# A change to a kernel

A Trainium2 kernel in raw Bass. Each change is traced through the code before it is run; then its result is given, and at the end why.

## The inputs

From the reference program:

~~~python
kernel_name = 'mk_vit_tower_d1_tok_img1024_r4_2ecd1b'
~~~

The reference program's inputs, by name, type and shape:

~~~text
x: float32 [32, 96, 96, 3]
L0_tok_W_proj: float32 [256, 768]
L0_tok_b_proj: float32 [256]
L0_tok_pos_emb: float32 [36, 256]
L0_attn_Wq: float32 [256, 256]
L0_attn_Wk: float32 [256, 256]
L0_attn_Wv: float32 [256, 256]
L0_attn_Wo: float32 [256, 256]
L0_ffn_gate_w: float32 [8, 256]
L0_ffn_w1: float32 [8, 256, 704]
L0_ffn_w2: float32 [8, 704, 256]
L0_ffn_w3: float32 [8, 256, 704]
L0_ffn_sw1: float32 [256, 384]
L0_ffn_sw2: float32 [384, 256]
L0_ffn_sw3: float32 [256, 384]
~~~

## The kernel

This version passes the check below. Parts that the changes do not touch are left out, as marked.

~~~python
from contextlib import ExitStack
import concourse.bass as bass
from concourse import mybir
F32 = mybir.dt.float32
F16 = mybir.dt.float16
I32 = mybir.dt.int32
U32 = mybir.dt.uint32
ALU = mybir.AluOpType
ACT = mybir.ActivationFunctionType
AX = mybir.AxisListType
P = 128
IMAGES, SIDE, CH, PATCH = 32, 96, 3, 16
PER_SIDE = SIDE // PATCH
SEQ = PER_SIDE * PER_SIDE
TOK = IMAGES * SEQ
D = 256
DC = D // P
PD = PATCH * PATCH * CH
PDC = PD // P
RUN = PATCH * CH
TILES = TOK // P
HEADS, HD = 16, 16
VW = 32
GIMG = 3
GT = GIMG * SEQ
GROUPS = -(-IMAGES // GIMG)
GPAD = GROUPS * GT
E, HID, SHID = 8, 704, 384
HALF = HID // 2
HC = -(-HID // P)
HLAST = HID - (HC - 1) * P
SHC = SHID // P
BLOCKS = (2 * TOK + E * (P - 1)) // P
SLOTS = BLOCKS * P
W1, W3, W2, WEXP = 0, DC * HID, 2 * DC * HID, 2 * DC * HID + HC * D
ROW = D + E + 1
SW = 2 * DC * SHID + SHC * D
STAGE = 3 * D
LATE_CHUNKS = ((), (0,), (1, 2), (3, 4), (5, 6), (7, 8), (9, 10), (11,), ())
WS, XS, HS = 256.0, 256.0, 16.0
PS, AS = 64.0, 64.0
QSCALE = HD ** -0.5 * AS / (XS * WS)
LN_EPS = 1e-5
ATT_EPS = 1e-6
def vit_moe(nc, x, w_proj, b_proj, pos_emb, wq, wk, wv, wo, gate_w, w1, w2, w3, sw1, sw2, sw3, out):
    ctx = ExitStack()
    with ctx:
        def sb(name, shape, dt=F32):
            return ctx.enter_context(nc.sbuf_tensor(name, shape, dt))
        def sem(name):
            return ctx.enter_context(nc.semaphore(name))
        slots_x = nc.dram_tensor("slots_x", [SLOTS, ROW], F32, kind="Internal").ap()
        acc = nc.dram_tensor("acc", [TOK + P, D], F32, kind="Internal").ap()
# ... lines 54 to 73 left out
        hres = sb("hres", [P, TILES, D])
        xh2 = sb("xh2", [P, TILES, ROW])
        ob = sb("ob", [P, 3 * PD])
        pxT = ob[:, 0:2 * PD].bitcast(F16).rearrange("p (s h q) -> p s h q", s=2, h=2)
# ... lines 78 to 95 left out
        stage_late = fw[:, o - 2 * D - HC * P // 2:o - 2 * D - HC * P // 2 + STAGE]
        assert 3 * ROW >= STAGE and o - 2 * D - HC * P // 2 >= PDC * D + 4 * D
        assert o - 2 * D - HC * P // 2 + STAGE <= PDC * D + 7 * D
        ident = sb("ident", [P, P])
# ... lines 100 to 115 left out
        def over(n):
            v = ob[:, small[0]:small[0] + n]
            small[0] += n
            assert small[0] <= 3 * PD
            return v
        def te(n=TILES):
            return over(n * E).rearrange("p (t e) -> p t e", e=E)
# ... lines 123 to 136 left out
        onehot = over(BLOCKS * E).rearrange("p (b e) -> p b e", e=E)
        meta = sb("meta", [P, BLOCKS, E + 1])
        wts = sb("wts", [P, BLOCKS])
        slot = sb("slot", [P, 2, TILES], I32)
        blk = sb("blk", [P, BLOCKS], I32)
        bank = [ctx.enter_context(nc.psum_tensor(f"bank{i}", [P, 512], F32)) for i in range(8)]
        OP = (5, 6, 7)
        S = {}
        def s(name):
            if name not in S:
                S[name] = sem(name)
            return S[name]
        for n in ("wproj_in w_in gate_in bias_in pos_in px_in0 px_in1 px_in2 stage_in0 stage_in1 stage_in2 w_scaled w_hi w_lo zero_done "
                  "pool_step ident_s consts w_tr fw_hi fw_lo gateT_s px_tr px_hi px_lo h_mm h_res st ag sd rs xh x_tr x_hi x_lo "
                  "qk_mm qk_hi qk_lo v_mm v_ev s_mm sq a_rdy o_mm o_raw o_turn o_z o_r o_n oT_mm oT_hi oT_lo pad_z "
                  "op_mm op_res st2 ag2 sd2 rs2 xh2_s x2_tr x2_f x2_hi x2_lo lg_mm rt ex_s pre_mm sel_s slot_s blk_s "
                  "g_mm g_act g_mul g_tr g_hi g_lo y_mm y_add scat x_in0 x_in1 bx_tr bx_hi bx_lo bg0 bg1 ba0 ba1 bm meta_in "
                  "stage_z tok_i bh_tr bh_hi bh_lo by_mm by_ev acc_init acc_add out_s pb_add").split():
            s(n)
# ... lines 156 to 159 left out
        def load_patches(eng, G, W):
            for w in range(2):
                c = (2 * W + w) * RUN
                eng.dma_start(px[64 * w:64 * w + 64, W, :].rearrange("p (a r) -> p a r", a=PATCH),
                              xv[G, :, :, c:c + RUN]).then_inc(s(f"px_in{W}"), 16)
        def expert_chunk(e, c):
            if c < 4:
                w, k = (w1, w3)[c // 2], c % 2
                return c * HID, HID, [(P, 1, 0, HID, w[bass.ds(e, 1), k * P:(k + 1) * P, :].rearrange("e p n -> p e n"))]
            rows = w2[bass.ds(e, 1)]
            if c == 4:
                return W2, 3 * D, [(P, 3, 0, 3 * D, rows[:, 0:3 * P, :].rearrange("e (k p) n -> p (e k) n", p=P))]
            return W2 + 3 * D, 3 * D, [
                (P, 2, 0, 2 * D, rows[:, 3 * P:5 * P, :].rearrange("e (k p) n -> p (e k) n", p=P)),
                (HLAST, 1, 2 * D, 3 * D, rows[:, 5 * P:HID, :].rearrange("e p n -> p e n"))]
        def shared_chunk(c):
            if c < 2:
                return c * DC * SHID, DC * SHID, [(P, DC, 0, DC * SHID, (sw1, sw3)[c].rearrange("(k p) n -> p k n", p=P))]
            k0, k1 = ((0, 2), (2, 3))[c - 2]
            return (2 * DC * SHID + k0 * D, (k1 - k0) * D,
                    [(P, k1 - k0, 0, (k1 - k0) * D, sw2[k0 * P:k1 * P, :].rearrange("(k p) n -> p k n", p=P))])
        def arrived(e, c):
            late = (32, 16, 16)[c % 3] if isinstance(e, int) and e >= 6 else 0
            return e * 32 + c // 3 * 16 + 16 + late if c % 3 < 2 else e * 48 + c // 3 * 32 + 16 + late
        def staged(c, late):
            return (stage[:, 0], stage[:, 1], stage_late if late else stage_early)[c % 3]
        def is_late(e):
            return isinstance(e, int) and e >= 6
        def load_chunk(eng, c, late, pieces, split):
            if split is not None:
                eng.wait_ge(s("w_lo"), split)
            for parts, k, lo, hi, src in pieces:
                eng.dma_start(staged(c, late)[0:parts, lo:hi].rearrange("p (k n) -> p k n", k=k),
                              src).then_inc(s(f"stage_in{c % 3}"), 16)
        def load_expert_chunk(eng, e, c):
            split = e * 6 + c - 2 + (4 if is_late(e) else 0)
            if isinstance(e, int) and e == 0 and c < 3:
                split = None
            elif isinstance(e, int) and e == 6 and c < 3:
                split = (40, 38, 39)[c]
            load_chunk(eng, c, is_late(e), expert_chunk(e, c)[2], split)
        def split_hi(act, dst, size, c, late, count):
            act.wait_ge(s(f"stage_in{c % 3}"), count)
            nc.scalar.activation(dst, staged(c, late)[:, 0:size], ACT.Copy, scale=WS).then_inc(s("w_hi"), 1)
        def split_lo_pool(pool, dst, hi, size, c, n):
            pool.wait_ge(s("w_hi"), n + 1)
            nc.gpsimd.tensor_scalar(staged(c, True)[:, 0:size], staged(c, True)[:, 0:size], WS, None,
                                    ALU.mult).then_inc(s("w_scaled"), 1)
            pool.wait_ge(s("w_scaled"), n - 35)
            nc.gpsimd.tensor_tensor(dst, staged(c, True)[:, 0:size], hi, ALU.subtract).then_inc(s("w_lo"), 1)
        def split_lo(dve, dst, hi, size, c, late, n):
            dve.wait_ge(s("w_hi"), n + 1)
            nc.vector.scalar_tensor_tensor(dst, staged(c, late)[:, 0:size], WS, hi, ALU.mult, ALU.subtract).then_inc(s("w_lo"), 1)
        def expert_at(e, half, off, size):
            return experts[:, bass.ds(e * (2 * WEXP) + (half * WEXP + off), size)]
        def expert_hi(act, e, c):
            off, size, _ = expert_chunk(e, c)
            split_hi(act, expert_at(e, 0, off, size), size, c, is_late(e), arrived(e, c))
        def expert_lo(dve, e, c):
            off, size, _ = expert_chunk(e, c)
            split_lo(dve, expert_at(e, 1, off, size), expert_at(e, 0, off, size), size, c, is_late(e),
                     e * 6 + c + (4 if is_late(e) else 0))
        def shared_hi(act, c):
            off, size, _ = shared_chunk(c)
            split_hi(act, shared_w[:, 0, off:off + size], size, c, True,
                     (6 * 48 if c % 3 == 2 else 6 * 32) + 16 * (c // 3) + 16)
        def shared_lo(pool, c):
            off, size, _ = shared_chunk(c)
            split_lo_pool(pool, shared_w[:, 1, off:off + size], shared_w[:, 0, off:off + size], size, c, 36 + c)
        def x1_at(half, c, T):
            return x1T[:, half, c, 0:TOK].rearrange("p (j t w) -> p t w j", t=TILES, w=2)[:, T]
        def turned_o(c, nj):
            return bank[7][:, c * GT:(c + 1) * GT].rearrange("p (j q) -> p q j", j=6)[:, :, 0:nj]
        @block.sync
        def _(sp):
            for W in range(3):
                load_patches(sp, 0, W)
            for T in range(3, TILES):
                sp.wait_ge(s("px_tr"), T - 2)
                load_patches(sp, T // 3, T % 3)
            sp.wait_ge(s("stage_z"), 1)
            for c in range(6):
                load_expert_chunk(sp, 0, c)
            with sp.Fori(1, 5) as e:
                for c in range(6):
                    load_expert_chunk(sp, e, c)
            for c in range(6):
                load_expert_chunk(sp, 5, c)
            for c in range(4):
                if c == 2:
                    sp.wait_ge(s("v_mm"), GROUPS)
                load_chunk(sp, c, True, shared_chunk(c)[2], 34 + c)
            for e in range(6, 8):
                for c in range(6):
                    load_expert_chunk(sp, e, c)
            sp.wait_ge(s("scat"), 16 * 2 * TILES)
            sp.dma_start(meta[:, :, :], slots_x.rearrange("(b p) d -> p b d", p=P)[:, :, D:ROW]).then_inc(s("meta_in"), 16)
            def load(b, a):
                sp.dma_start(xblk[:, a, :], slots_x[bass.ds(b * P, P), 0:D]).then_inc(s(f"x_in{a}"), 16)
            load(0, 0)
            load(1, 1)
            with sp.Fori(0, (BLOCKS - 3) // 2) as i:
                for a in (0, 1):
                    sp.wait_ge(s("bx_tr"), 2 * i + a + 1)
                    load(2 * i + a + 2, a)
            sp.wait_ge(s("bx_tr"), BLOCKS - 2)
            load(BLOCKS - 1, 0)
            sp.wait_ge(s("acc_add"), 16 * BLOCKS)
            sp.dma_start(outv, acc[0:TOK, :]).then_inc(s("out_s"), 16)
            sp.wait_ge(s("out_s"), 16)
        @block.gpsimd
        def _(pool):
            n = [0]
            def step(ins):
                n[0] += 1
                ins.then_inc(s("pool_step"), 1)
                pool.wait_ge(s("pool_step"), n[0])
            step(nc.gpsimd.memset(ident[:, :], 0.0))
            nc.gpsimd.affine_select(out=ident[:, :], in_=ident[:, :], compare_op=ALU.not_equal, fill=1.0,
                                    base=0, pattern=[[-1, P]], channel_multiplier=1).then_inc(s("ident_s"), 1)
            for w in range(2):
                for b in range(2):
                    pool.dma_start(hres[64 * w + b:64 * w + 64:2, :, :],
                                   pos_emb[18 * b + w:18 * b + 18:2, :].unsqueeze(0).to_broadcast([32, TILES, D])
                                   ).then_inc(s("pos_in"), 16)
            nc.gpsimd.memset(tri[:, :], 1.0)
            nc.gpsimd.memset(ones[:, :], 1.0)
            nc.gpsimd.memset(one[:, :], 1.0)
            nc.gpsimd.memset(eps[:, :], LN_EPS)
            nc.gpsimd.memset(even[:, :], 0.0)
            nc.gpsimd.memset(odd[:, :], QSCALE)
            step(nc.gpsimd.memset(amask[:, :], 1.0))
            step(nc.gpsimd.affine_select(out=tri[:, :], in_=tri[:, :], compare_op=ALU.is_gt, fill=0.0,
                                         base=0, pattern=[[1, P]], channel_multiplier=-1))
            for r in range(4):
                step(nc.gpsimd.memset(even[32 * r:32 * r + HD, :], QSCALE))
                step(nc.gpsimd.memset(odd[32 * r:32 * r + HD, :], 0.0))
            step(nc.gpsimd.affine_select(out=amask[0:GT, :], in_=amask[0:GT, :], compare_op=ALU.is_ge, fill=0.0,
                                         base=0, pattern=[[1, GT]], channel_multiplier=-1))
            nc.gpsimd.affine_select(out=amask[0:GT, :].rearrange("p (i q) -> p i q", i=GIMG),
                                    in_=amask[0:GT, :].rearrange("p (i q) -> p i q", i=GIMG),
                                    compare_op=ALU.is_ge, fill=0.0, base=0,
                                    pattern=[[-SEQ, GIMG], [0, SEQ]], channel_multiplier=1).then_inc(s("consts"), 1)
            pool.wait_ge(s("consts"), 1)
            nc.gpsimd.memset(stage_early[HLAST:P, 2 * D:], 0.0).then_inc(s("stage_z"), 1)
            pool.wait_ge(s("stage_z"), 1)
            nc.gpsimd.memset(x1T[:, :, :, TOK:GPAD], 0.0).then_inc(s("pad_z"), 1)
            step(nc.gpsimd.memset(vaug[:, :, :, HD:VW], 0.0))
            nc.gpsimd.memset(vaug[:, :, :, HD:HD + 1], 1.0).then_inc(s("pad_z"), 1)
            for e in range(E):
                nc.gpsimd.memset(rank[:, e:e + 1], float(E - e))
            for t in range(TILES):
                nc.gpsimd.memset(thr[:, t:t + 1], float(P * t))
            for b in range(BLOCKS):
                nc.gpsimd.memset(bidx[:, b:b + 1], float(b))
            nc.gpsimd.iota(tokid[:, :], pattern=[[2, TILES]], base=0, channel_multiplier=18).then_inc(s("tok_i"), 1)
            pool.wait_ge(s("pos_in"), 16 * 4)
            pool.wait_ge(s("bias_in"), 16)
            for T in range(0, TILES, 3):
                nc.gpsimd.tensor_tensor(hres[:, T:T + 3, :], hres[:, T:T + 3, :],
                                        bias_b.unsqueeze(1).to_broadcast([P, 3, D]), ALU.add).then_inc(s("pb_add"), 1)
            pool.wait_ge(s("w_tr"), 6)
            step(nc.gpsimd.memset(xh2[:, 0:3, :], 0.0))
            step(nc.gpsimd.iota(xh2[:, 0:3, ROW - 1:ROW].bitcast(I32), pattern=[[0, 3], [0, 1]], base=TOK,
                                channel_multiplier=1))
            sv = slots_x.rearrange("(n p) d -> p n d", p=P)
            for i, a in enumerate(range(0, BLOCKS, 3)):
                k = min(3, BLOCKS - a)
                pool.wait_ge(s("s_mm"), 4 * (i + 1))
                pool.dma_start(sv[:, a:a + k, :], xh2[:, 0:k, :]).then_inc(s("zero_done"), 16)
            pool.dma_start(acc[TOK:TOK + P, :], xh2[:, 0, 0:D]).then_inc(s("zero_done"), 16)
            pool.wait_ge(s("w_lo"), 36)
            for c in range(4):
                shared_lo(pool, c)
            pool.wait_ge(s("slot_s"), 1)
            pool.wait_ge(s("zero_done"), 16 * (-(-BLOCKS // 3) + 1))
            for T in range(TILES):
                for k in range(2):
                    pool.indirect_dma_start(slots_x, bass.IndirectOffsetOnAxis(slot[:, k, T:T + 1], 0),
                                            xh2[:, T, :], None).then_inc(s("scat"), 16)
            pool.wait_ge(s("acc_init"), 32 * TILES)
            pool.wait_ge(s("meta_in"), 16)
            for b in range(BLOCKS):
                if b:
                    pool.wait_ge(s("acc_add"), 16 * b)
                pool.wait_ge(s("by_ev"), b + 1)
                pool.indirect_dma_start(acc, bass.IndirectOffsetOnAxis(meta[:, b, E:E + 1].bitcast(I32), 0),
                                        ysb[:, b % 2, :], None, compute_op=ALU.add).then_inc(s("acc_add"), 16)
        @block.scalar
        def _(act):
            act.dma_start(wproj_nat, w_proj.rearrange("(c p) d -> p c d", p=P)).then_inc(s("wproj_in"), 16)
            act.dma_start(bias_b, b_proj.unsqueeze(0).to_broadcast([P, D])).then_inc(s("bias_in"), 16)
            for m, w in enumerate((wq, wk, wv, wo)):
                act.dma_start(w_nat[:, m], w.rearrange("(c p) d -> p c d", p=P)).then_inc(s("w_in"), 16)
            act.dma_start(gnat, gate_w).then_inc(s("gate_in"), 16)
            act.wait_ge(s("w_tr"), 1)
# ... lines 356 to 358 left out
            def w_hi(m):
                act.wait_ge(s("w_tr"), m + 2)
                nc.scalar.activation(wT[:, 0, m], bank[7][:, :], ACT.Copy, scale=WS).then_inc(s("fw_hi"), 1)
            def px_hi(T):
                act.wait_ge(s("px_tr"), T + 1)
                b = 2 * (T % 2)
                nc.scalar.activation(pxT[:, T % 2, 0, 0:512], bank[b][:, :], ACT.Copy, scale=PS).then_inc(s("px_hi"), 1)
                nc.scalar.activation(pxT[:, T % 2, 0, 512:PD], bank[b + 1][:, 0:D], ACT.Copy, scale=PS).then_inc(s("px_hi"), 1)
            def x_hi(T):
                act.wait_ge(s("x_tr"), T + 1)
                for c in range(DC):
                    ins = nc.scalar.activation(x1_at(0, c, T), bank[6][:, c * P:(c + 1) * P].rearrange("p (w j) -> p w j", w=2),
                                               ACT.Copy, scale=XS)
                ins.then_inc(s("x_hi"), 1)
            def std_dev(T, sfx):
                act.wait_ge(s("ag" + sfx), T + 1)
                nc.scalar.activation(std[:, T:T + 1], mv[:, T, 1:2], ACT.Sqrt, bias=eps[:, :]).then_inc(s("sd" + sfx), 1)
# ... lines 376 to 391 left out
            def v_ev(g, a):
                act.wait_ge(s("v_mm"), g + 1)
                nc.scalar.activation(vaug[0:GT, a, :, 0:HD], bank[1][0:GT, 0:D].rearrange("p (h d) -> p h d", h=HEADS),
                                     ACT.Copy, scale=1 / (XS * WS)).then_inc(s("v_ev"), 1)
            def qk_hi(g, a):
                act.wait_ge(s("qk_mm"), g + 1)
                b = bank[0][:, 0:4 * GT].rearrange("p (m q) -> p m q", m=4)
                nc.scalar.activation(qk[:, a, 0, 0:2, :], b[:, 0:2, :], ACT.Copy, scale=even[:, :])
                nc.scalar.activation(qk[:, a, 0, 2:4, :], b[:, 0:2, :], ACT.Copy, scale=odd[:, :])
                nc.scalar.activation(qk[:, a, 0, 4:6, :], b[:, 2:4, :], ACT.Copy,
                                     scale=AS / (XS * WS)).then_inc(s("qk_hi"), 1)
            def squares(g, a):
                for r in range(4):
                    act.wait_ge(s("s_mm"), 4 * g + r + 1)
                    nc.scalar.activation(probs[0:GT, a, 4 * r:4 * r + 4, :],
                                         bank[2 + r][0:GT, 0:4 * GT].rearrange("p (h q) -> p h q", h=4),
                                         ACT.Square, bias=one[0:GT, :], scale=1 / (AS * AS)).then_inc(s("sq"), 1)
            def oT_hi(g, nj):
                act.wait_ge(s("oT_mm"), g + 1)
                for c in range(DC):
                    ins = nc.scalar.activation(oT[:, 0, c, :, bass.ds(6 * g, nj)], turned_o(c, nj), ACT.Copy, scale=AS)
                ins.then_inc(s("oT_hi"), 1)
            def o_evict(g):
                act.wait_ge(s("o_mm"), g + 1)
                if not (isinstance(g, int) and g == 0):
                    act.wait_ge(s("o_turn"), g)
                nc.scalar.copy(oraw, bank[6][:, 0:4 * GT].rearrange("p (i q) -> p i q", i=4)).then_inc(s("o_raw"), 1)
# ... lines 419 to 452 left out
            def x2_ev(T):
                act.wait_ge(s("x2_tr"), T + 1)
                if T >= 2:
                    act.wait_ge(s("lg_mm"), T - 1)
                b = bank[2 + T % 2][:, 0:D]
                nc.scalar.copy(x2f[:, T % 2].rearrange("p c q -> p (c q)"), b).then_inc(s("x2_f"), 1)
                nc.scalar.activation(x2T[:, T, 0].rearrange("p c q -> p (c q)"), b, ACT.Copy,
                                     scale=XS).then_inc(s("x2_hi"), 1)
# ... lines 461 to 470 left out
            def g_act(T):
                act.wait_ge(s("g_mm"), T + 1)
                if T:
                    act.wait_ge(s("g_mul"), T)
                nc.scalar.activation(gate[:, 0:SHID], bank[2 * (T % 2)][:, 0:SHID], ACT.Silu,
                                     scale=1 / (XS * WS)).then_inc(s("g_act"), 1)
            def g_hi(T):
                act.wait_ge(s("g_tr"), T + 1)
                nc.scalar.activation(shid[:, 0].rearrange("p c q -> p (c q)"), bank[6][:, 0:SHID],
                                     ACT.Copy, scale=HS).then_inc(s("g_hi"), 1)
            def acc_init(T):
                act.wait_ge(s("y_add"), T + 1)
                for w in range(2):
                    act.dma_start(accv[T, w], hres[64 * w:64 * w + 64, T, :]).then_inc(s("acc_init"), 16)
            def bx_hi(b):
                act.wait_ge(s("bx_tr"), b + 1)
                nc.scalar.activation(xT[:, 0].rearrange("p c q -> p (c q)"), bank[7][:, 0:D], ACT.Copy,
                                     scale=XS).then_inc(s("bx_hi"), 1)
# ... lines 489 to 500 left out
            def silu(b):
                for i in range(2):
                    act.wait_ge(s(f"bg{i}"), b + 1)
                    nc.scalar.activation(gate[:, i * HALF:(i + 1) * HALF], bank[2 * i][:, 0:HALF], ACT.Silu,
                                         scale=1 / (XS * WS)).then_inc(s(f"ba{i}"), 1)
            def h_hi(b):
                act.wait_ge(s("bh_tr"), b + 1)
                nc.scalar.activation(hidT[:, 0, 0:4, :].rearrange("p c q -> p (c q)"), bank[4][:, :], ACT.Copy,
                                     scale=HS).then_inc(s("bh_hi"), 1)
                nc.scalar.activation(hidT[:, 0, 4, :], bank[5][:, 0:P], ACT.Copy, scale=HS)
                nc.scalar.activation(hidT[0:HLAST, 0, 5, :], bank[5][0:HLAST, P:2 * P], ACT.Copy,
                                     scale=HS).then_inc(s("bh_hi"), 1)
# ... lines 513 to 519 left out
        def _(dve):
            v = nc.vector
            for i in range(3):
                dve.wait_ge(s("fw_hi"), i + 1)
                v.scalar_tensor_tensor(wprojT[:, 1, i * 512:(i + 1) * 512], bank[4 + i][:, :], WS,
                                       wprojT[:, 0, i * 512:(i + 1) * 512], ALU.mult, ALU.subtract).then_inc(s("fw_lo"), 1)
            def w_lo(m):
                dve.wait_ge(s("fw_hi"), m + 4)
                v.scalar_tensor_tensor(wT[:, 1, m], bank[7][:, :], WS, wT[:, 0, m], ALU.mult,
                                       ALU.subtract).then_inc(s("fw_lo"), 1)
            def px_lo(T, i):
                c0, c1 = ((0, 512), (512, PD))[i]
                b = bank[2 * (T % 2) + i]
                dve.wait_ge(s("px_hi"), 2 * T + i + 1)
                v.scalar_tensor_tensor(pxT[:, T % 2, 1, c0:c1], b[:, 0:c1 - c0], PS, pxT[:, T % 2, 0, c0:c1],
                                       ALU.mult, ALU.subtract).then_inc(s("px_lo"), 1)
            def ln_res(T, res, mm, psum, scale):
                dve.wait_ge(s(mm), T + 1)
                v.scalar_tensor_tensor(hres[:, T, :], psum, scale, hres[:, T, :], ALU.mult, ALU.add).then_inc(s(res), 1)
            def ln_stats(T, sfx, res):
                dve.wait_ge(s(res), T + 1)
                v.bn_stats(stats[:, T, :], hres[:, T, :]).then_inc(s("st" + sfx), 1)
            def ln_moments(T, sfx):
                dve.wait_ge(s("st" + sfx), T + 1)
                v.bn_aggr(mv[:, T, :], stats[:, T, :]).then_inc(s("ag" + sfx), 1)
            def ln_rstd(T, sfx):
                dve.wait_ge(s("sd" + sfx), T + 1)
                v.reciprocal(rstd[:, T:T + 1], std[:, T:T + 1]).then_inc(s("rs" + sfx), 1)
            def ln_apply(T, sfx, xh, dst):
                dve.wait_ge(s("rs" + sfx), T + 1)
                v.tensor_scalar(dst, hres[:, T, :], mv[:, T, 0:1], rstd[:, T:T + 1], ALU.subtract,
                                ALU.mult).then_inc(s(xh), 1)
            def x_lo(T, c):
                dve.wait_ge(s("x_hi"), T + 1)
                v.scalar_tensor_tensor(x1_at(1, c, T), bank[6][:, c * P:(c + 1) * P].rearrange("p (w j) -> p w j", w=2),
                                       XS, x1_at(0, c, T), ALU.mult, ALU.subtract).then_inc(s("x_lo"), 1)
# ... lines 556 to 558 left out
            def patch_res(T):
                if T % 3 == 0:
                    dve.wait_ge(s("pb_add"), T // 3 + 1)
                ln_res(T, "h_res", "h_mm", bank[4 + T % 2][:, 0:D], 1 / (PS * WS))
# ... lines 563 to 565 left out
            for T in range(TILES):
# ... lines 567 to 573 left out
                if T < 4:
                    w_lo(T)
                if T + 1 < TILES:
                    patch_res(T + 1)
# ... lines 578 to 584 left out
            def qk_lo(g, a):
                dve.wait_ge(s("qk_hi"), g + 1)
                b = bank[0][:, 0:4 * GT].rearrange("p (m q) -> p m q", m=4)
                for m, scale in enumerate((even[:, :], odd[:, :], AS / (XS * WS))):
                    ins = v.scalar_tensor_tensor(qk[:, a, 1, 2 * m:2 * m + 2, :], b[:, 2 * (m // 2):2 * (m // 2) + 2, :],
                                                 scale, qk[:, a, 0, 2 * m:2 * m + 2, :], ALU.mult, ALU.subtract)
                ins.then_inc(s("qk_lo"), 1)
            def oT_lo(g, nj):
                dve.wait_ge(s("oT_hi"), g + 1)
                for c in range(DC):
                    at = [oT[:, h, c, :, bass.ds(6 * g, nj)] for h in range(2)]
                    ins = v.scalar_tensor_tensor(at[1], turned_o(c, nj), AS, at[0], ALU.mult, ALU.subtract)
                ins.then_inc(s("oT_lo"), 1)
            def masked(g, a):
                for r in range(4):
                    dve.wait_ge(s("sq"), 4 * g + r + 1)
                    pr = probs[0:GT, a, 4 * r:4 * r + 4, :]
                    v.scalar_tensor_tensor(pr, pr, 1.0, amask[0:GT, :].unsqueeze(1).to_broadcast([GT, 4, GT]),
                                           ALU.add, ALU.mult).then_inc(s("a_rdy"), 1)
            def o_norm(g, a):
                dve.wait_ge(s("o_turn"), g + 1)
                ov = bank[7][0:GT, :].rearrange("p (h d) -> p h d", h=HEADS)
                v.tensor_scalar(zz[0:GT, a, :], ov[:, :, HD], 2 * ATT_EPS, None, ALU.add).then_inc(s("o_z"), 1)
                dve.wait_ge(s("o_z"), g + 1)
                v.reciprocal(rz[0:GT, a, :], zz[0:GT, a, :]).then_inc(s("o_r"), 1)
                dve.wait_ge(s("o_r"), g + 1)
                v.tensor_tensor(onorm[0:GT, a, :].rearrange("p (h d) -> p h d", h=HEADS), ov[:, :, 0:HD],
                                rz[0:GT, a, :].unsqueeze(2).to_broadcast([GT, HEADS, HD]), ALU.mult).then_inc(s("o_n"), 1)
# ... lines 613 to 645 left out
            dve.wait_ge(s("tok_i"), 2)
            def x2_lo(T):
                dve.wait_ge(s("x2_hi"), T + 1)
                v.scalar_tensor_tensor(x2T[:, T, 1].rearrange("p c q -> p (c q)"), bank[2 + T % 2][:, 0:D], XS,
                                       x2T[:, T, 0].rearrange("p c q -> p (c q)"), ALU.mult,
                                       ALU.subtract).then_inc(s("x2_lo"), 1)
            def attended_res(T):
                ln_res(T, "op_res", "op_mm", bank[OP[T % 3]][:, 0:D], 1 / (AS * WS))
# ... lines 654 to 656 left out
            for T in range(TILES):
# ... lines 658 to 663 left out
                if T:
                    x2_lo(T - 1)
                if T + 1 < TILES:
                    ln_moments(T + 1, "2")
                if T < 2:
                    expert_lo(dve, 5, 4 + T)
            x2_lo(TILES - 1)
            n = [0]
            def step(ins):
                n[0] += 1
                ins.then_inc(s("rt"), 1)
                dve.wait_ge(s("rt"), n[0])
            def bc(col):
                return col.unsqueeze(2).to_broadcast([P, TILES, E])
# ... lines 678 to 681 left out
                step(v.tensor_reduce(lmax, lg, AX.X, ALU.max))
                step(v.tensor_tensor(ldiff, lg, bc(lmax), ALU.subtract))
                dve.wait_ge(s("ex_s"), 1)
                step(v.tensor_reduce(esum, ex, AX.X, ALU.add))
                step(v.reciprocal(rsum, esum))
                step(v.tensor_tensor(score, ex, bc(rsum), ALU.mult))
                step(v.tensor_reduce(w_1, score, AX.X, ALU.max))
                step(v.tensor_tensor(eq1, score, bc(w_1), ALU.is_equal))
                step(v.tensor_tensor(cand1, eq1, rank[:, :].unsqueeze(1).to_broadcast([P, TILES, E]), ALU.mult))
                step(v.tensor_reduce(best1, cand1, AX.X, ALU.max))
                step(v.tensor_tensor(sel1, cand1, bc(best1), ALU.is_equal))
                step(v.scalar_tensor_tensor(score2, sel1, -2.0, score, ALU.mult, ALU.add))
                step(v.tensor_reduce(w_2, score2, AX.X, ALU.max))
                step(v.tensor_tensor(eq2, score2, bc(w_2), ALU.is_equal))
                step(v.tensor_tensor(cand2, eq2, rank[:, :].unsqueeze(1).to_broadcast([P, TILES, E]), ALU.mult))
                step(v.tensor_reduce(best2, cand2, AX.X, ALU.max))
                step(v.tensor_tensor(sel2, cand2, bc(best2), ALU.is_equal))
                v.tensor_tensor(sel, sel1, sel2, ALU.add).then_inc(s("sel_s"), 1)
            def slot_weights():
                v.tensor_copy(xh2[:, :, ROW - 1].bitcast(I32), tokid[:, :])
                v.tensor_tensor(xh2[:, :, D:D + E], score, sel1, ALU.mult).then_inc(s("rt"), 1)
                n[0] += 1
                dve.wait_ge(s("rt"), n[0])
                step(v.tensor_tensor(ps1, score, sel2, ALU.mult))
                step(v.tensor_tensor(xh2[:, :, D:D + E], xh2[:, :, D:D + E], ps1, ALU.add))
            def count_tokens():
                v.memset(tsum[0][:, 0:8, :], 0.0)
                v.memset(tsum[1][:, 0:8, :], 0.0)
                v.memset(csum[0][:, 0:8], 0.0)
                v.memset(csum[1][:, 0:8], 0.0)
                dve.wait_ge(s("pre_mm"), 1)
                step(v.tensor_copy(tsum[0][:, 8:, :], bank[5][:, P:P + TILES * E].rearrange("p (t e) -> p t e", e=E)))
                for i, d in enumerate((1, 2, 4, 8)):
                    was, now = tsum[i % 2], tsum[1 - i % 2]
                    step(v.tensor_tensor(now[:, 8:, :], was[:, 8:, :], was[:, 8 - d:8 - d + TILES, :], ALU.add))
                step(v.tensor_tensor(cmp_n, incl[:, 7 + TILES, :].unsqueeze(2).to_broadcast([P, E, TILES]),
                                     thr[:, :].unsqueeze(1).to_broadcast([P, E, TILES]), ALU.is_gt))
                step(v.tensor_reduce(csum[0][:, 8:], cmp_n, AX.X, ALU.add))
                for i, d in enumerate((1, 2, 4)):
                    was, now = csum[i % 2], csum[1 - i % 2]
                    step(v.tensor_tensor(now[:, 8:], was[:, 8:], was[:, 8 - d:8 - d + E], ALU.add))
            def place_tokens():
                step(v.tensor_tensor(pos, bank[5][:, 0:TILES * E].rearrange("p (t e) -> p t e", e=E),
                                     incl[:, 7:7 + TILES, :], ALU.add))
                step(v.scalar_tensor_tensor(pos, ends[:, 7:7 + E].unsqueeze(1).to_broadcast([P, TILES, E]),
                                            float(P), pos, ALU.mult, ALU.add))
                v.tensor_tensor(ps1, pos, sel1, ALU.mult)
                step(v.tensor_tensor(ps2, pos, sel2, ALU.mult))
                v.tensor_reduce(slot1f, ps1, AX.X, ALU.add)
                step(v.tensor_reduce(slot2f, ps2, AX.X, ALU.add))
                v.tensor_copy(slot[:, 0, :], slot1f)
                v.tensor_copy(slot[:, 1, :], slot2f).then_inc(s("slot_s"), 1)
            def blocks_experts():
                step(v.tensor_tensor(cmp_b, ends[:, 8:].unsqueeze(1).to_broadcast([P, BLOCKS, E]),
                                     bidx[:, :].unsqueeze(2).to_broadcast([P, BLOCKS, E]), ALU.is_le))
                step(v.tensor_reduce(blkf, cmp_b, AX.X, ALU.add))
                v.tensor_scalar(blk[:, :], blkf, float(E - 1), None, ALU.min).then_inc(s("blk_s"), 1)
                step(v.tensor_scalar(rblk, blkf, float(E - 1), -1.0, ALU.min, ALU.mult))
                step(v.tensor_scalar(rblk, rblk, float(E), None, ALU.add))
                step(v.tensor_tensor(onehot, rank[:, :].unsqueeze(1).to_broadcast([P, BLOCKS, E]),
                                     rblk.unsqueeze(2).to_broadcast([P, BLOCKS, E]), ALU.is_equal))
            def g_mul(T):
                dve.wait_ge(s("g_act"), T + 1)
                if T:
                    dve.wait_ge(s("g_tr"), T)
                v.scalar_tensor_tensor(hid[:, 0:SHID], bank[2 * (T % 2) + 1][:, 0:SHID], 1 / (XS * WS), gate[:, 0:SHID],
                                       ALU.mult, ALU.mult).then_inc(s("g_mul"), 1)
            def g_lo(T):
                dve.wait_ge(s("g_hi"), T + 1)
                v.scalar_tensor_tensor(shid[:, 1].rearrange("p c q -> p (c q)"), bank[6][:, 0:SHID], HS,
                                       shid[:, 0].rearrange("p c q -> p (c q)"), ALU.mult,
                                       ALU.subtract).then_inc(s("g_lo"), 1)
            def y_add(T):
                dve.wait_ge(s("y_mm"), T + 1)
                v.scalar_tensor_tensor(hres[:, T, :], bank[4][:, 0:D], 1 / (HS * WS), hres[:, T, :],
                                       ALU.mult, ALU.add).then_inc(s("y_add"), 1)
            def bx_lo(b):
                dve.wait_ge(s("bx_hi"), b + 1)
                v.scalar_tensor_tensor(xT[:, 1].rearrange("p c q -> p (c q)"), bank[7][:, 0:D], XS,
                                       xT[:, 0].rearrange("p c q -> p (c q)"), ALU.mult,
                                       ALU.subtract).then_inc(s("bx_lo"), 1)
            def shared_tile(T):
                if T:
                    y_add(T - 1)
                g_lo(T)
                if T + 1 < TILES:
                    g_mul(T + 1)
                if T == 1:
                    dve.wait_ge(s("w_lo"), 40)
                for c in LATE_CHUNKS[T]:
                    expert_lo(dve, 6 + c // 6, c % 6)
            choose_experts()
            g_mul(0)
            slot_weights()
            count_tokens()
            shared_tile(0)
            place_tokens()
            shared_tile(1)
            blocks_experts()
            for T in range(2, TILES):
                shared_tile(T)
            bx_lo(0)
            y_add(TILES - 1)
            def slot_scores():
                dve.wait_ge(s("meta_in"), 16)
                step(v.tensor_tensor(erow, meta[:, :, 0:E], onehot, ALU.mult))
                step(v.tensor_reduce(wts[:, :], erow, AX.X, ALU.add))
            def mul(b):
                for i in range(2):
                    dve.wait_ge(s(f"ba{i}"), b + 1)
                    ins = v.scalar_tensor_tensor(hid[:, i * HALF:(i + 1) * HALF], bank[2 * i + 1][:, 0:HALF],
                                                 1 / (XS * WS), gate[:, i * HALF:(i + 1) * HALF], ALU.mult, ALU.mult)
                ins.then_inc(s("bm"), 1)
            def y_ev(b, a, added):
                if added is not None:
                    dve.wait_ge(s("acc_add"), added)
                dve.wait_ge(s("by_mm"), b + 1)
                v.tensor_scalar(ysb[:, a, :], bank[6][:, 0:D], wts[:, bass.ds(b, 1)], 1 / (HS * WS),
                                ALU.mult, ALU.mult).then_inc(s("by_ev"), 1)
            def h_lo(b):
                dve.wait_ge(s("bh_hi"), 2 * b + 1)
                v.scalar_tensor_tensor(hidT[:, 1, 0:4, :].rearrange("p c q -> p (c q)"), bank[4][:, :], HS,
                                       hidT[:, 0, 0:4, :].rearrange("p c q -> p (c q)"), ALU.mult, ALU.subtract)
                dve.wait_ge(s("bh_hi"), 2 * b + 2)
                v.scalar_tensor_tensor(hidT[:, 1, 4, :], bank[5][:, 0:P], HS, hidT[:, 0, 4, :], ALU.mult, ALU.subtract)
                v.scalar_tensor_tensor(hidT[0:HLAST, 1, 5, :], bank[5][0:HLAST, P:2 * P], HS, hidT[0:HLAST, 0, 5, :],
                                       ALU.mult, ALU.subtract).then_inc(s("bh_lo"), 1)
            for b in range(3):
                mul(b)
                bx_lo(b + 1)
                if b == 0:
                    slot_scores()
                if b:
                    y_ev(b - 1, (b - 1) % 2, None)
                h_lo(b)
            with dve.Fori(0, (BLOCKS - 5) // 2) as i:
                for a in (0, 1):
                    b = 2 * i + a + 3
                    mul(b)
                    bx_lo(b + 1)
                    y_ev(b - 1, a, 16 * (2 * i + a) + 16)
                    h_lo(b)
            for b in range(BLOCKS - 2, BLOCKS):
                mul(b)
                if b + 1 < BLOCKS:
                    bx_lo(b + 1)
                y_ev(b - 1, (b - 1) % 2, 16 * (b - 2))
                h_lo(b)
            y_ev(BLOCKS - 1, 0, 16 * (BLOCKS - 2))
        @block.tensor
        def _(pe):
            t = nc.tensor
            def passes(psum, stat, hi, lo, first, last):
                t.matmul(psum, stat(0), lo, start=first, stop=False)
                t.matmul(psum, stat(0), hi, start=False, stop=False)
                return t.matmul(psum, stat(1), hi, start=False, stop=last)
            def tr(T):
                pe.wait_ge(s(f"px_in{T % 3}"), 32 * (T // 3) + 32)
                for k in range(PDC):
                    ins = t.transpose(bank[2 * (T % 2) + k // 4][:, (k % 4) * P:(k % 4 + 1) * P],
                                      px[:, T % 3, k * P:(k + 1) * P], ident[:, :])
                ins.then_inc(s("px_tr"), 1)
            def turn_wproj():
                pe.wait_ge(s("wproj_in"), 16)
                for c in range(DC):
                    for k in range(PDC):
                        ins = t.transpose(bank[4 + k // 2][:, (k % 2) * D + c * P:(k % 2) * D + (c + 1) * P],
                                          wproj_nat[:, c, k * P:(k + 1) * P], ident[:, :])
                ins.then_inc(s("w_tr"), 1)
            def turn_w(m):
                if m == 0:
                    pe.wait_ge(s("w_in"), 64)
                else:
                    pe.wait_ge(s("fw_lo"), 3 + m)
                for c in range(DC):
                    for k in range(DC):
                        ins = t.transpose(bank[7][:, k * D + c * P:k * D + (c + 1) * P],
                                          w_nat[:, m, c, k * P:(k + 1) * P], ident[:, :])
                ins.then_inc(s("w_tr"), 1)
            def turn_gate():
                pe.wait_ge(s("gate_in"), 16)
                pe.wait_ge(s("fw_lo"), 7)
                for k in range(DC):
                    ins = t.transpose(bank[7][:, k * E:(k + 1) * E], gnat[:, k * P:(k + 1) * P], ident[0:E, 0:E])
                ins.then_inc(s("w_tr"), 1)
            def mm(T):
                pe.wait_ge(s("px_lo"), 2 * T + 2)
                if T == 0:
                    pe.wait_ge(s("fw_lo"), 3)
                elif T >= 2:
                    pe.wait_ge(s("h_res"), T - 1)
                for k in range(PDC):
                    ins = passes(bank[4 + T % 2][:, 0:D], lambda h: pxT[:, T % 2, h, k * P:(k + 1) * P],
                                 wprojT[:, 0, k * D:(k + 1) * D], wprojT[:, 1, k * D:(k + 1) * D], k == 0, k == PDC - 1)
                ins.then_inc(s("h_mm"), 1)
            def xt(T):
                pe.wait_ge(s("xh"), T + 1)
                if T:
                    pe.wait_ge(s("x_lo"), DC * T)
                for k in range(DC):
                    ins = t.transpose(bank[6][:, k * P:(k + 1) * P], xh1[:, T % 3, k * P:(k + 1) * P], ident[:, :])
                ins.then_inc(s("x_tr"), 1)
# ... lines 884 to 916 left out
            def scores(g, a):
                pe.wait_ge(s("qk_lo"), g + 1)
                for pair in ((0, 1), (2, 3)):
                    for c in range(DC):
                        for key, query in ((0, 1), (0, 0), (1, 0)):
                            for r in pair:
                                rows = slice(32 * r, 32 * r + 32)
                                ins = t.matmul(bank[2 + r][0:GT, 2 * c * GT:2 * (c + 1) * GT],
                                               qk[rows, a, key, 4 + c, :], qk[rows, a, query, c:c + 3:2, :],
                                               start=(key, query) == (0, 1), stop=key == 1)
                                if c == DC - 1 and key == 1:
                                    ins.then_inc(s("s_mm"), 1)
            def values(g, a):
                if not (isinstance(g, int) and g == 0):
                    pe.wait_ge(s("o_raw"), g)
                pe.wait_ge(s("v_ev"), g + 1)
                for r in range(4):
                    pe.wait_ge(s("a_rdy"), 4 * g + r + 1)
                    for i in range(4):
                        h = 8 * (i // 2) + 2 * r + i % 2
                        n = 32 * (h % 4)
                        ins = t.matmul(bank[6][n:n + VW, h // 4 * GT:(h // 4 + 1) * GT], vaug[0:GT, a, h, :],
                                       probs[0:GT, a, 4 * r + i, :], start=True, stop=True)
                ins.then_inc(s("o_mm"), 1)
            def by_query(g, before):
                pe.wait_ge(s("o_raw"), g + 1)
                if before:
                    pe.wait_ge(s("oT_lo"), g)
                for i in range(4):
                    ins = t.transpose(bank[7][0:GT, i * P:(i + 1) * P], oraw[:, i, :], ident[:, :])
                ins.then_inc(s("o_turn"), 1)
            def turn_o(g, a):
                pe.wait_ge(s("o_n"), g + 1)
                for k in range(DC):
                    ins = t.transpose(bank[7][:, k * GT:(k + 1) * GT], onorm[0:GT, a, k * P:(k + 1) * P],
                                      ident[0:GT, 0:GT])
                ins.then_inc(s("oT_mm"), 1)
            def attend(g, a):
                start = g if isinstance(g, int) else 2
                scores(g, a)
                if start >= 1:
                    by_query(g - 1, start >= 2)
                if start < GROUPS - 1:
                    project(g + 1, 1 - a)
                values(g, a)
                if start >= 1:
                    turn_o(g - 1, 1 - a)
            project(0, 0, first=True)
            attend(0, 0)
            attend(1, 1)
            attend(2, 0)
            with pe.Fori(1, 4) as i:
                attend(2 * i + 1, 1)
                attend(2 * i + 2, 0)
            attend(9, 1)
            attend(10, 0)
            by_query(GROUPS - 1, True)
            turn_o(GROUPS - 1, 0)
            pe.wait_ge(s("oT_lo"), GROUPS)
            def oproj(T):
                if T >= 3:
                    pe.wait_ge(s("op_res"), T - 2)
                for k in range(DC):
                    ins = passes(bank[OP[T % 3]][:, 0:D], lambda h: oT[:, h, k, 2 * T:2 * T + 2, :].rearrange("p w j -> p (w j)"),
                                 wT[:, 0, 3, k * D:(k + 1) * D], wT[:, 1, 3, k * D:(k + 1) * D], k == 0, k == DC - 1)
                ins.then_inc(s("op_mm"), 1)
            def x2t(T):
                pe.wait_ge(s("xh2_s"), T + 1)
                for k in range(DC):
                    ins = t.transpose(bank[2 + T % 2][:, k * P:(k + 1) * P], xh2[:, T, k * P:(k + 1) * P], ident[:, :])
                ins.then_inc(s("x2_tr"), 1)
            def logits(T):
                pe.wait_ge(s("x2_f"), T + 1)
                for k in range(DC):
                    ins = t.matmul(bank[4][:, T * E:(T + 1) * E], x2f[:, T % 2, k, :], gateT[:, k, :],
                                   start=(k == 0), stop=(k == DC - 1))
                ins.then_inc(s("lg_mm"), 1)
            def s_up(T):
                if T >= 2:
                    pe.wait_ge(s("g_mul"), T - 1)
                for i in range(2):
                    for k in range(DC):
                        o = (i * DC + k) * SHID
                        ins = passes(bank[2 * (T % 2) + i][:, 0:SHID], lambda h: x2T[:, T, h, k, :],
                                     shared_w[:, 0, o:o + SHID], shared_w[:, 1, o:o + SHID], k == 0, k == DC - 1)
                ins.then_inc(s("g_mm"), 1)
            for T in range(3):
                oproj(T)
            for T in range(TILES):
                if T >= 2:
                    pe.wait_ge(s("x2_lo"), T - 1)
                x2t(T)
                if T + 3 < TILES:
                    oproj(T + 3)
                if T:
                    logits(T - 1)
                if T == 7:
                    pe.wait_ge(s("w_lo"), 38)
                    s_up(0)
            logits(TILES - 1)
            pe.wait_ge(s("w_lo"), 40)
            pe.wait_ge(s("x2_lo"), TILES)
            s_up(1)
            pe.wait_ge(s("consts"), 1)
            pe.wait_ge(s("sel_s"), 1)
            selr = sel.rearrange("p t e -> p (t e)")
            t.matmul(bank[5][:, 0:TILES * E], tri[:, :], selr, start=True, stop=True)
            t.matmul(bank[5][:, P:P + TILES * E], ones[:, :], selr, start=True, stop=True).then_inc(s("pre_mm"), 1)
            def s_turn(T):
                pe.wait_ge(s("g_mul"), T + 1)
                if T:
                    pe.wait_ge(s("g_lo"), T)
                for k in range(SHC):
                    ins = t.transpose(bank[6][:, k * P:(k + 1) * P], hid[:, k * P:(k + 1) * P], ident[:, :])
                ins.then_inc(s("g_tr"), 1)
            def s_down(T):
                pe.wait_ge(s("g_lo"), T + 1)
                if T:
                    pe.wait_ge(s("y_add"), T)
                for k in range(SHC):
                    o = 2 * DC * SHID + k * D
                    ins = passes(bank[4][:, 0:D], lambda h: shid[:, h, k, :], shared_w[:, 0, o:o + D],
                                 shared_w[:, 1, o:o + D], k == 0, k == SHC - 1)
                ins.then_inc(s("y_mm"), 1)
            def bx(b, a, count):
                pe.wait_ge(s(f"x_in{a}"), count)
                for k in range(DC):
                    ins = t.transpose(bank[7][:, k * P:(k + 1) * P], xblk[:, a, k * P:(k + 1) * P], ident[:, :])
                ins.then_inc(s("bx_tr"), 1)
            for T in range(TILES):
                if 1 <= T < TILES - 1:
                    s_up(T + 1)
                if T:
                    s_down(T - 1)
                s_turn(T)
            bx(0, 0, 16)
            s_down(TILES - 1)
            pe.wait_ge(s("y_add"), TILES)
            pe.wait_ge(s("blk_s"), 1)
            pe.wait_ge(s("w_lo"), 52)
            def expert_of(b):
                return pe.value_load(blk[0:1, bass.ds(b, 1)], min_val=0, max_val=E - 1)
            def up(b):
                e = expert_of(b)
                pe.wait_ge(s("bx_lo"), b + 1)
                for i in range(2):
                    for j, base in enumerate((W1, W3)):
                        for k in range(DC):
                            o = base + k * HID + i * HALF
                            ins = passes(bank[2 * i + j][:, 0:HALF], lambda h: xT[:, h, k, :],
                                         expert_at(e, 0, o, HALF), expert_at(e, 1, o, HALF), k == 0, k == DC - 1)
                    ins.then_inc(s(f"bg{i}"), 1)
            def bturn(b):
                pe.wait_ge(s("bm"), b + 1)
                for k in range(HC):
                    m = P if k < HC - 1 else HLAST
                    ins = t.transpose(bank[4 + k // 4][0:m, (k % 4) * P:(k % 4 + 1) * P], hid[:, k * P:k * P + m],
                                      ident[:, :])
                ins.then_inc(s("bh_tr"), 1)
            def down(b):
                e = expert_of(b)
                pe.wait_ge(s("bh_lo"), b + 1)
                for k in range(HC):
                    m = P if k < HC - 1 else HLAST
                    o = W2 + k * D
                    ins = passes(bank[6][:, 0:D], lambda h: hidT[0:m, h, k, :], expert_at(e, 0, o, D)[0:m],
                                 expert_at(e, 1, o, D)[0:m], k == 0, k == HC - 1)
                ins.then_inc(s("by_mm"), 1)
            up(0)
            bx(1, 1, 16)
            bturn(0)
            with pe.Fori(0, (BLOCKS - 3) // 2) as i:
                for a in (0, 1):
                    b = 2 * i + a + 1
                    up(b)
                    bx(b + 1, a, 16 * i + 32)
                    down(b - 1)
                    bturn(b)
            up(BLOCKS - 2)
            bx(BLOCKS - 1, 0, 16 * ((BLOCKS + 1) // 2))
            down(BLOCKS - 3)
            bturn(BLOCKS - 2)
            up(BLOCKS - 1)
            down(BLOCKS - 2)
            bturn(BLOCKS - 1)
            down(BLOCKS - 1)
_INS = ["x", "L0_tok_W_proj", "L0_tok_b_proj", "L0_tok_pos_emb", "L0_attn_Wq", "L0_attn_Wk", "L0_attn_Wv", "L0_attn_Wo",
        "L0_ffn_gate_w", "L0_ffn_w1", "L0_ffn_w2", "L0_ffn_w3", "L0_ffn_sw1", "L0_ffn_sw2", "L0_ffn_sw3"]
def kernel(**inputs):
    import numpy as np
    import concourse.bacc as bacc
    from concourse.bass_utils import run_bass_kernel_spmd
    nc = bacc.Bacc("TRN2", target_bir_lowering=False, num_devices=1)
    arrays, args = {}, []
    for name in _INS:
        a = np.ascontiguousarray(inputs[name])
        arrays[f"in_{name}"] = a
        args.append(nc.dram_tensor(f"in_{name}", a.shape, mybir.dt.from_np(a.dtype), kind="ExternalInput").ap())
    args.append(nc.dram_tensor("out_0", (IMAGES, SEQ, D), F32, kind="ExternalOutput").ap())
# ... lines 1116 to 1119 left out
~~~

## The check

Each version is built for the chip and then run in the instruction-level simulator with its race detector on. The run must end, and the outputs must be finite and agree with the reference within bounds. A version can fail by a data race, a semaphore race, a deadlock, NaN or inf, wrong values, a read of memory that it has not written, or a refusal by the build. The simulator fills memory that was never written with NaN and refuses most reads of bytes that still belong to an earlier tile. The race detector takes semaphore waits and drains, with what follows from them, as order. Queue order serves between TensorE's matmuls and transposes, except in the row-tile case below; on another engine it does not order a compute instruction's write after an earlier compute instruction's read, whatever the distance. It also counts as data races, when nothing orders them, two engines on one PSUM bank and 32-partition quadrant, reads included; two matmuls from different row tiles of one tiling mode into one bank and quadrant; and two Pool instructions in which different Q7 cores both read or both write the same 16 partitions, the cores being counted from each operand's start partition. A wait on an engine's compute instruction covers its earlier compute instructions. Most reads of SBUF or PSUM bytes last written under another tensor's name are refused, padding included.

## Change 1, to the kernel above

~~~diff
--- before.py
+++ after.py
@@ -253,10 +253,10 @@
                 for c in range(6):
                     load_expert_chunk(sp, e, c)
             sp.wait_ge(s("scat"), 16 * 2 * TILES)
-            sp.dma_start(meta[:, :, :], slots_x.rearrange("(b p) d -> p b d", p=P)[:, :, D:ROW]).then_inc(s("meta_in"), 16)
             def load(b, a):
                 sp.dma_start(xblk[:, a, :], slots_x[bass.ds(b * P, P), 0:D]).then_inc(s(f"x_in{a}"), 16)
             load(0, 0)
+            sp.dma_start(meta[:, :, :], slots_x.rearrange("(b p) d -> p b d", p=P)[:, :, D:ROW]).then_inc(s("meta_in"), 16)
             load(1, 1)
             with sp.Fori(0, (BLOCKS - 3) // 2) as i:
                 for a in (0, 1):
@@ -774,8 +774,8 @@
             g_mul(0)
             slot_weights()
             count_tokens()
+            place_tokens()
             shared_tile(0)
-            place_tokens()
             shared_tile(1)
             blocks_experts()
             for T in range(2, TILES):
@@ -1010,12 +1010,9 @@
                     oproj(T + 3)
                 if T:
                     logits(T - 1)
-                if T == 7:
-                    pe.wait_ge(s("w_lo"), 38)
-                    s_up(0)
             logits(TILES - 1)
             pe.wait_ge(s("w_lo"), 40)
-            pe.wait_ge(s("x2_lo"), TILES)
+            s_up(0)
             s_up(1)
             pe.wait_ge(s("consts"), 1)
             pe.wait_ge(s("sel_s"), 1)
~~~

### Trace

1. The hunks, in order.
   - SP: the `meta` DMA from `slots_x` moves from before `load(0, 0)` to after it. Semaphores `meta_in`, `x_in0`.
   - DVE: `place_tokens()` moves ahead of `shared_tile(0)`. Touches bank 5, `incl`, `ends`, `pos`, `slot`, `slot_s`.
   - PE: `s_up(0)` (banks 0 and 1, `g_mm`) moves from T == 7 to after `logits(TILES - 1)`, and its `w_lo` 38 wait goes. The wait `pe.wait_ge(s("x2_lo"), TILES)` before `s_up(1)` (banks 2 and 3) is removed.

2. SP hunk. TILES = 32*36/128 = 9. The source `slots_x` is settled by `sp.wait_ge(s("scat"), 16 * 2 * TILES)` = 288, which stays before both DMAs. `meta` and `xblk` are different destinations with different semaphores. Readers of `meta` wait: `dve.wait_ge(s("meta_in"), 16)` and `pool.wait_ge(s("meta_in"), 16)`. `bx(0, 0, 16)` waits on `x_in0` only. No order rested on the two DMAs' queue positions. Closed.

3. DVE hunk. Does `place_tokens` need anything from `shared_tile(0)`? It reads `incl` and `ends`, finished by stepped instructions of `count_tokens`, and bank 5 columns 0:72. The bank 5 matmuls precede or carry `pre_mm`, awaited in `count_tokens`. `sel1` and `sel2` come from stepped instructions. Bank 5 is not written again until `bturn(0)`, which needs `bm`. `shared_tile(0)` waits on `g_hi` and then on `g_act` 2; the PE side needs `g_mul` 1, issued earlier as `g_mul(0)`. No cycle arises.

4. `slot_s` now rises earlier, so can scatters and block loads overtake late shared work? The pool's scatters read `xh2` and `slot`, whose writes precede `slot_s`. On SP, `load` follows all expert chunks; e = 7, c = 5 has split 7*6+5-2+4 = 49, so SP still waits for `w_lo` 49. That is reached with late chunk 8 (6*6+8+4 = 48, then +1), in `shared_tile(5)`. The block loads are hardly advanced. Closed for the printed lines; the placement of `xblk` is left out.

5. PE hunk, first half: `s_up(0)`. It writes banks 0 and 1, reads `x2T[:, 0]` and `shared_w`. `w_lo` 40 covers the removed 38. `x2T[:, 0, 1]` needs `x2_lo` 1, and `x2t(8)` waits for `x2_lo` 7. Its consumer `g_act(0)` waits for `g_mm` 1. Where ACT issues `g_act(0)` relative to `x2_ev(8)` is left out, so a cycle there cannot be judged.

6. PE hunk, second half: `s_up(1)`. For T = 1 `s_up` contains no wait, since `if T >= 2:` fails. Its matmuls write `bank[2 * (T % 2) + i]` = bank 2, then bank 3, columns 0:384, all quadrants. Who last used those banks? `x2t(T)` transposes into `bank[2 + T % 2]`: T = 7 into bank 3, T = 8 into bank 2. They are read by ACT in `x2_ev` (two instructions) and by DVE in `x2_lo`.

7. Which waits remain between those reads and `s_up(1)`? `x2t(8)` waits `x2_lo` >= 7, which covers `x2_lo(0)` to `x2_lo(6)`. `logits(8)` waits `x2_f` >= 9, incremented by `nc.scalar.copy(x2f...)`. The next ACT instruction, with `.then_inc(s("x2_hi"), 1)`, reads bank 2 again and is not covered. `x2_lo(8)` starts only after `x2_hi` 9, so it is later still. `x2_lo(7)` on bank 3 is also outside the 7 awaited.

8. Does `pe.wait_ge(s("w_lo"), 40)` order them indirectly? Counts 37 to 40 come from the pool's `split_lo_pool`, whose inputs are `w_hi` and its own `w_scaled`. The DVE's `expert_lo(dve, 5, 4 + T)` for T < 2 precedes `x2_lo(1)` onward, and the DVE's late chunks come after `dve.wait_ge(s("w_lo"), 40)`. Neither covers DVE's `x2_lo(7)` or `x2_lo(8)`. `w_hi` of shared chunk 3 comes from ACT at a place left out; even if it followed `x2_ev(8)`, that would order only the ACT read, not the DVE read `bank[2 + T % 2][:, 0:D]`.

9. Could `s_up(0)` supply the order? It is twelve matmuls without a wait on DVE or ACT; time spent is not order. `sel_s`, which would cover all DVE work so far, is awaited after `s_up(1)`. The Trainium skill's PSUM page says that a TensorE write and a VectorE or ScalarE read in one bank and quadrant collide rather than being arbitrated.

10. Weighing: `s_up(1)` on bank 2 is unordered with the DVE read of `x2_lo(8)`, on every schedule, since no semaphore path exists; bank 3 with `x2_lo(7)` likewise. A cycle through `g_act(0)` would be possible only by unseen lines. The other two hunks close. The forecast is a PSUM data race between PE and DVE (and possibly ACT) on bank 2.

Verdict before the run: it fails with a data race (chance of passing: 4 in 100).

### Result

The version failed with a data race.

~~~text
PsumBankConflict: PSUM bank conflict (core 0): PE WRITE(bank2) and the earlier Activation READ(bank2) both use PSUM bank 2, partitions 0-31, and nothing orders them: the earlier instruction is Activation instruction #248 and engine PE is only synchronized with Activation instructions through #247.
Prior Instruction I-997 : ACT Activation out=[dt.float16@xa_set+4096:[[4752, 128], [1, 256]]] in=[dt.float32@bank2_set:[[512, 128], [1, 256]], 0, 256, 0] func=ActivationFunctionType.Copy  update:S[x2_hi]++1
Current Instruction I-3277 :  PE Matmult out=[dt.float32@bank2_set:[[512, 128], [1, 384]]] in=[dt.float16@shared_w_set+2304:[[4608, 128], [1, 384]], dt.float16@xa_set+512:[[4752, 128], [1, 128]]] start_tensor_calc=True stop_tensor_calc=False tile_size=(128, 128) tile_position=(0, 0) 
~~~

## Trying a fix

Steps 6 and 7 found it: PE I-3277, reading `xa_set+512`, opens `s_up(1)`; Activation I-997 (#248, output `xa_set+4096`) is `x2_ev(8)`'s `x2_hi` read, beyond #247, its `x2_f` copy. The removed `x2_lo` wait must return before `s_up(1)`; `s_up(0)` needs none.

~~~diff
--- before.py
+++ after.py
@@ -1014,4 +1014,5 @@
             pe.wait_ge(s("w_lo"), 40)
             s_up(0)
+            pe.wait_ge(s("x2_lo"), TILES)
             s_up(1)
             pe.wait_ge(s("consts"), 1)
~~~

`x2_lo` at 9 covers the DVE reads of banks 2 and 3 and, through the wait for `x2_hi` 9, the ACT reads. `x2_lo(8)` precedes `choose_experts()` and needs nothing from `s_up(1)`, so no cycle arises. `s_up(0)` keeps its later place. PE had passed it in the failing run. The moved DVE and SP lines keep their waits; overlays in left-out lines are the remaining risk. Chance of passing: 93 in 100.

The patched version passed the check.

The run confirms that the restored wait clears the conflict and that the order now built does not deadlock; no chip ran it. It cures the fault and keeps all three moves, none tested alone. PE now starts `s_up(1)` only after `x2_lo(8)`. "must return" is too strong: moving `pe.wait_ge(s("sel_s"), 1)` ahead of `s_up(1)` would also order these reads, since DVE raises `sel_s` after `x2_lo(8)`; that variant was not run.

## Why change 1 failed

The deciding rule is the check's, and the Trainium skill's PSUM page agrees: two engines may use one bank and quadrant only with an order between them. Before the change the `TILES` wait on DVE's last read supplied it, carrying ACT's read along.

By that page a chip does not arbitrate: it raises an error and readers mostly get wrong data. The hazard is real, though the time `s_up(0)` takes might hide it.

The trace in hindsight. Step 7 decided it, and its reading of `x2_f` holds. Rechecked: `s_up(0)` is 2\*2\*3 = 12 matmuls, and `w_lo` 49 is reached in `shared_tile(5)`.

Step 10 put the DVE pair first and ACT as possible; the message names the ACT pair. The DVE pairs were never reported. For `x2_lo(8)` the message still bears step 10 out: that read waits for `x2_hi` 9, so a path from it to PE would have covered #248 as well. For `x2_lo(7)`, "no semaphore path exists" goes beyond the evidence: the printed lines show none, but parts of the ACT and DVE streams are left out.

Steps 5 and 8 left ACT's order open because lines are left out. The message shows that no unseen path covered the second ACT read. The patched version keeps the late `s_up(0)`, the early `place_tokens()` and the moved `meta` DMA, so the possible cycle through `g_act(0)` and the doubt of step 4 about `xblk` are settled for the check in that combination.

To carry over. When a wait before a PSUM write is removed, list every access by another engine to that bank's written quadrants since the last fill, and check that a remaining order, direct or through other waits, covers the last one on each engine; a semaphore raised by the first of two reads on one engine does not cover the second.
